# A change to a kernel

A Trainium2 kernel in raw Bass. Each change is traced through the code before it is run; then its result is given, and at the end why.

## The inputs

From the reference program:

~~~python
kernel_name = 'mk_xattn_ffn_d1_seqx_r8_5c8827'
~~~

The reference program's inputs, by name, type and shape:

~~~text
x: float32 [1, 1024, 128]
ctx_1024: float32 [1, 6404, 128]
L0_xattn_w_cq: float32 [128]
L0_xattn_b_cq: float32 []
L0_xattn_w_c: float32 [128]
L0_xattn_b_c: float32 []
L0_xattn_w_q: float32 [128]
L0_xattn_b_q: float32 []
L0_xattn_W_l: float32 [128, 512]
L0_xattn_b_l: float32 [128]
L0_ffn_wr: float32 [128, 8]
L0_ffn_br: float32 [8]
L0_ffn_w1: float32 [8, 128, 512]
L0_ffn_b1: float32 [8, 512]
L0_ffn_w2: float32 [8, 512, 128]
L0_ffn_b2: float32 [8, 128]
~~~

## The kernel

This version passes the check below. Parts that the changes do not touch are left out, as marked.

~~~python
import concourse.bass as bass
from concourse import mybir
from contextlib import ExitStack
import math
F32 = mybir.dt.float32
F16 = mybir.dt.float16
I32 = mybir.dt.int32
ACT = mybir.ActivationFunctionType
ALU = mybir.AluOpType
AX = mybir.AxisListType
P = 128
def build(nc, x, ctxT, ctx, w3, b3, wlT, b_l, wr, br, w1, b1, w2, b2, out):
    N, D = x.shape
    Q = ctx.shape[0]
    E, _, F = w1.shape
    T = N // P
# ... lines 17 to 20 left out
    FC = F // P
    CH = 512
    NCH = -(-Q // CH)
    GR = 2 * CH
    NG = -(-Q // GR)
    TW = GR // P
    TAILP = QP - (NG - 1) * GR
    QE = Q - (NG - 1) * GR
    GS = 16.0
# ... lines 30 to 41 stand in the diff
    SLOTS = 8
    PARTS = 4
    BANKS = 3
    CHUNK = 256
    def cols(k, size):
        return k * size, min((k + 1) * size, Q)
# ... lines 48 to 50 left out
    with es:
        def sb(name, shape, dt=F32):
            return es.enter_context(nc.sbuf_tensor(name, shape, dt))
        def sem(name):
            return es.enter_context(nc.semaphore(name))
        c_sb = sb("c_sb", [P, T, D])
# ... lines 57 to 59 left out
        stageT = sb("stageT", [P, Q])
        w1p = sb("w1p", [P, 2, E * F], F16)
        w2p = sb("w2p", [P, 2, E * F], F16)
# ... lines 63 to 65 left out
        S = sb("S", [P, SLOTS, GR])
# ... lines 67 to 69 left out
        PT = sb("PT", [P, 2 * QT, P], F16)
        a_sb = sb("a_sb", [P, N])
        g32 = a_sb
        idf = sb("idf", [P, P])
        ones = sb("ones", [P, P])
# ... lines 75 to 97 left out
        eb = sb("eb", [P, T])
        es1 = sb("es1", [P, 1])
# ... lines 100 to 103 left out
        wrs = sb("wrs", [P, E])
        brs = sb("brs", [P, E])
        stageN = PT[:, :, :].rearrange("p j c -> p (j c)").bitcast(F32)
        x_re = stageT[:, XRE:XRE + N].rearrange("p (t d) -> p t d", d=D)
        b12 = stageT[:, XRE + N:XRE + N + (F + D) // 2].bitcast(F16)
        pick = stageT[:, E * F:E * F + E * P // 2].bitcast(F16).rearrange("p (e w) -> p e w", w=P)
        empty = stageT[:, E * F + E * P // 2:E * F + E * P // 2 + ROW]
        before = sb("before", [P, P], F16)
        ones16 = sb("ones16", [P, P], F16)
# ... lines 113 to 119 stand in the diff
        aT, caT = qTh[:, 0:2 * N].bitcast(F32), qTh[:, 2 * N:4 * N].bitcast(F32)
        pay = qTl[:, 0:2 * T * ROW].bitcast(F32).rearrange("p (t w) -> p t w", w=ROW)
        at = [0]
        late = S[:, 3:SLOTS, :].rearrange("p s w -> p (s w)")
        def carve(n, dt=F32):
            at[0] += n
# ... lines 126 to 150 stand in the diff
        psS = [es.enter_context(nc.psum_tensor(f"psS{i}", [P, GR], F32)) for i in range(BANKS)]
        psX = es.enter_context(nc.psum_tensor("psX", [P, CH], F32))
        psO = es.enter_context(nc.psum_tensor("psO", [P, CH], F32))
        psA = [psO, psX]
# ... lines 155 to 199 left out
        eb_ready = sem("eb_ready")
        q2c_in_psum = sem("q2c_in_psum")
# ... lines 202 to 205 left out
        x2n_ready = sem("x2n_ready")
        x2T_in_psum = sem("x2T_in_psum")
        x2T_ready = sem("x2T_ready")
        router_in_psum = sem("router_in_psum")
        chosen_ready = sem("chosen_ready")
        ranks_in_psum = sem("ranks_in_psum")
        dve_chain = sem("dve_chain")
        route_consts = sem("route_consts")
# ... lines 214 to 218 left out
        slots_emptied = sem("slots_emptied")
        tokens_ready = sem("tokens_ready")
        experts_ready = sem("experts_ready")
        pos_ready = sem("pos_ready")
        rows_sent = sem("rows_sent")
        rows_landed = [sem(f"rows_landed{g}") for g in range(len(BATCHES))]
        xT_in_psum = sem("xT_in_psum")
        xT_high = sem("xT_high")
        xT_low = sem("xT_low")
        h_in_psum = sem("h_in_psum")
        h_high = sem("h_high")
        h_full = sem("h_full")
        h_low = sem("h_low")
        y_in_psum = sem("y_in_psum")
# ... lines 233 to 243 stand in the diff
        aT_psum = [psS[2][:, 0:CH], psS[2][:, CH:GR], psS[2][:, CH:GR], psO[:, 0:P]]
# ... lines 245 to 259 stand in the diff
            if pool_low(t, e):
                eng.wait_ge(low_pool_done, lows(t, e, True))
            else:
                eng.wait_ge(low_done, lows(t, e, False))
        def slot(t, e):
            return S[:, (t * (NG - 1) + e) % SLOTS, :] if e < NG - 1 else Send[:, t % 2, :]
        def bank(u, n):
            return psS[(u * NG + n) % BANKS]
# ... lines 268 to 273 left out
        def _(sp):
            sp.dma_start(x_sb[:, :, :], x.rearrange("(t p) d -> p t d", p=P)).then_inc(x_landed, 16)
            for n in range(NG):
                a, b = cols(n, GR)
                sp.dma_start(stageT[:, a:b], ctxT[:, a:b]).then_inc(qT_landed[n], 16)
# ... lines 279 to 286 left out
            sp.dma_start(wrs[:, :], wr).then_inc(late_landed, 16)
            sp.dma_start(wl[:, :, :], wlT.rearrange("(k p) o -> p k o", p=P)).then_inc(late_landed, 16)
# ... lines 289 to 292 left out
            sp.wait_ge(qTl_ready, len(DVE_LOW))
            sp.wait_ge(qTl_pool_ready, len(POOL_LOW))
            for k in range(H):
                sp.dma_start(stageT[:, k * WC:(k + 1) * WC].rearrange("p (e k d) -> p e k d", k=FC, d=D),
                             w2[k * n:(k + 1) * n].rearrange("e (k p) d -> p e k d", p=P)).then_inc(w_landed[H + k], 16)
            sp.dma_start(x_re, x.rearrange("(t p) d -> p t d", p=P)).then_inc(x_re_landed, 16)
            for r in (0, 32):
                sp.dma_start(b12f[r:r + E, 0:F], b1).then_inc(b12_landed, 16)
                sp.dma_start(b12f[r:r + E, F:F + D], b2).then_inc(b12_landed, 16)
            def transpose(t, e):
                wait_low(sp, t, e)
                if t > 0:
                    sp.wait_ge(pv_done, (t - 1) * NG + e + 1)
                else:
                    sp.wait_ge(qn_ready, e + 1)
                src, _, _, dst = piece(t, e)
                sp.dma_start_transpose(dst, src).then_inc(pT_landed[e], 16)
# ... lines 310 to 323 stand in the diff
            nc.gpsimd.memset(ones[:, :], 1.0).then_inc(consts_ready, 1)
            pool.wait_ge(consts_ready, 2)
            nc.gpsimd.affine_select(out=idf[:, :], in_=idf[:, :], compare_op=ALU.not_equal, fill=1.0, base=0,
                                    pattern=[[-1, P]], channel_multiplier=1).then_inc(consts_ready, 1)
            nc.gpsimd.memset(stageN[:, QF * D:QT * D], 0.0).then_inc(tail_zeroed, 1)
            nc.gpsimd.memset(Ptail[:, :, :], 0.0).then_inc(consts_ready, 1)
            for n in POOL_LOW:
                pool.wait_ge(qTh_ready, n + 1)
                for a in range(n * GR, (n + 1) * GR, CHUNK):
                    r = slice(a, a + CHUNK)
                    last = nc.gpsimd.tensor_tensor(qTl[:, r], stageT[:, r], qTh[:, r], ALU.subtract)
                last.then_inc(qTl_pool_ready, 1)
            for n in range(NG):
                pool.wait_ge(qnh_ready, n + 1)
                src, j0, j1 = ctx_rows(n)
                for j in range(j0, j1, 2):
                    k = min(j + 2, j1)
                    last = nc.gpsimd.tensor_tensor(qn[:, j:k, 1, :], src[:, j - j0:k - j0, :], qn[:, j:k, 0, :],
                                                   ALU.subtract)
                last.then_inc(qn_ready, 1)
            pool.wait_ge(late_gh_ready, 1)
            nc.gpsimd.tensor_tensor(gl[:, CH:N], g32[:, CH:N], gh[:, CH:N], ALU.subtract).then_inc(late_gl_ready, 1)
            step = [0]
            def then(ins):
                step[0] += 1
                ins.then_inc(route_consts, 1)
                pool.wait_ge(route_consts, step[0])
            def numbers(dst, n, pattern, base=0):
# ... lines 352 to 358 stand in the diff
                                         pattern=[[1, E], [-1, E]], channel_multiplier=0))
            then(nc.gpsimd.memset(ones16[:, :], 1.0))
            then(nc.gpsimd.affine_select(out=before[:, :], in_=ones16[:, :], compare_op=ALU.is_gt, fill=0.0, base=0,
                                         pattern=[[1, P]], channel_multiplier=-1))
            then(nc.gpsimd.iota(token[:, :], pattern=[[P, T]], base=0, channel_multiplier=1))
            def low_piece(t, e):
                pool.wait_ge(high_done, t * NG + e + 1)
                _, hi, lo, _ = piece(t, e)
                for a in range(0, GR, CHUNK):
                    r = slice(a, a + CHUNK)
                    last = nc.gpsimd.tensor_tensor(lo[:, r], slot(t, e)[:, r], hi[:, r], ALU.subtract)
                last.then_inc(low_pool_done, 1)
# ... lines 371 to 374 left out
            nc.gpsimd.tensor_tensor(b12[32:32 + E, :], b12f[32:32 + E, :], b12t[32:32 + E, :],
                                    ALU.subtract).then_inc(b12_ready, 1)
            pool.wait_ge(b12_ready, 1)
            nc.gpsimd.memset(empty[:, :], 0.0).then_inc(empty_ready, 1)
# ... lines 379 to 385 left out
            def split(n):
                parts, raw, at = (w1p, w1raw, n * WC) if n < H else (w2p, stageT, (n - H) * WC)
                src = raw[:, at:at + WC]
                pool.wait_ge(w_landed[n], 16)
                if n == H:
                    pool.wait_ge(w_low, H)
                for a in range(0, WC, CHUNK):
                    last = nc.gpsimd.tensor_copy(parts[:, 0, at + a:at + a + CHUNK], src[:, a:a + CHUNK])
                last.then_inc(w_high, 1)
                pool.wait_ge(w_high, n + 1)
                for a in range(0, WC, CHUNK):
                    last = nc.gpsimd.tensor_tensor(parts[:, 1, at + a:at + a + CHUNK], src[:, a:a + CHUNK],
                                                   parts[:, 0, at + a:at + a + CHUNK], ALU.subtract)
                last.then_inc(w_low, 1)
            low_piece(1, 3)
            pool.wait_ge(x_re_landed, 16)
            pool.wait_ge(late_landed, 16 * NLATE)
# ... lines 403 to 423 stand in the diff
                                        oob_is_err=False).then_inc(y_landed, 16)
            pool.wait_ge(y_landed, 16 * NB)
        @block.scalar
        def _(act):
            act.dma_start(vecs[:, 0:3], w3).then_inc(small_landed, 16)
            act.dma_start(b3s[:, :], b3.rearrange("(p o) -> p o", o=1)).then_inc(small_landed, 16)
            def deviation(n, t0, t1):
                act.wait_ge(var_ready, n)
                nc.scalar.activation(sc1[:, t0:t1], sc2[:, t0:t1], ACT.Sqrt).then_inc(sqrt_ready, 1)
# ... lines 433 to 435 left out
            for n in range(NG):
# ... lines 437 to 440 left out
                nc.scalar.copy(qTh[:, a:b], stageT[:, a:b]).then_inc(qTh_ready, 1)
# ... lines 442 to 455 left out
            nc.scalar.copy(gh[:, CH:N], g32[:, CH:N]).then_inc(late_gh_ready, 1)
# ... lines 457 to 461 left out
            def high(t, e):
# ... lines 463 to 470 left out
                _, hi, _, _ = piece(t, e)
                nc.scalar.copy(hi, slot(t, e)).then_inc(high_done, 1)
            for t in range(T):
# ... lines 474 to 488 stand in the diff
                nc.scalar.copy(xTp[:, 0, s0:s1, :], psXT[g % 2][:, 0:(s1 - s0) * P].rearrange("p (b w) -> p b w", w=P))\
                    .then_inc(xT_high, 1)
            def hidden(b):
                i = b % RING
                act.wait_ge(h_in_psum, b + 1)
                if b >= RING:
                    act.wait_ge(y_in_psum, b - RING + 1)
# ... lines 496 to 505 stand in the diff
        def _(dve):
            chain = [0]
            def link(ins):
                chain[0] += 1
                ins.then_inc(dve_chain, 1)
                dve.wait_ge(dve_chain, chain[0])
            norms = [0]
            def statistics(src, t0, t1):
                for t in range(t0, t1):
                    last = nc.vector.bn_stats(out=st[:, t, :], in_=src[:, t, :])
                link(last)
                for t in range(t0, t1):
                    last = nc.vector.bn_aggr(out=mv[:, t, :], in_=st[:, t, :])
                link(last)
            def normalise(src, dst, t0, t1, done):
                r = slice(t0, t1)
                nc.vector.tensor_scalar(sc2[:, r], mv[:, r, 1], EPS, None, ALU.add).then_inc(var_ready, 1)
                norms[0] += 1
                dve.wait_ge(sqrt_ready, norms[0])
                link(nc.vector.reciprocal(rstd[:, r], sc1[:, r]))
                link(nc.vector.tensor_tensor(sc1[:, r], rstd[:, r], rstd[:, r], ALU.mult))
                link(nc.vector.tensor_tensor(sc1[:, r], sc1[:, r], sc2[:, r], ALU.mult))
                link(nc.vector.tensor_scalar(sc1[:, r], sc1[:, r], -0.5, 1.5, ALU.mult, ALU.add))
                link(nc.vector.tensor_tensor(rstd[:, r], rstd[:, r], sc1[:, r], ALU.mult))
                for t in range(t0, t1):
                    nc.vector.tensor_scalar(dst[:, t, :], src[:, t, :], mv[:, t, 0:1], rstd[:, t:t + 1],
                                            ALU.subtract, ALU.mult).then_inc(done, 1)
# ... lines 533 to 570 left out
            def low(t, e):
                if pool_low(t, e):
                    return
                dve.wait_ge(high_done, t * NG + e + 1)
                _, hi, lo, _ = piece(t, e)
                nc.vector.tensor_tensor(lo, slot(t, e), hi, ALU.subtract).then_inc(low_done, 1)
            def attended(t):
                acc = psA[t % 2]
                nc.vector.tensor_reduce(out=Ls[:, :], in_=Lp[:, t * NG:(t + 1) * NG], axis=AX.X,
                                        op=ALU.add).then_inc(o_small, 1)
                dve.wait_ge(o_small, 3 * t + 1)
                nc.vector.reciprocal(Li[:, :], Ls[:, :]).then_inc(o_small, 1)
                dve.wait_ge(o_small, 3 * t + 2)
                dve.wait_ge(pv_done, (t + 1) * NG)
                nc.vector.tensor_scalar(otmp[:, :], acc[:, 0:D], Li[:, :], None, ALU.mult).then_inc(o_small, 1)
                dve.wait_ge(o_small, 3 * t + 3)
                nc.vector.scalar_tensor_tensor(out=a_sb[:, t * D:(t + 1) * D], in0=acc[:, D:2 * D],
                                               scalar=Li[:, :], in1=otmp[:, :], op0=ALU.mult,
                                               op1=ALU.add).then_inc(o_out, 1)
# ... lines 590 to 596 left out
            for u in range(1, T):
# ... lines 598 to 606 left out
                if u == 1:
                    dve.wait_ge(row_term_in_psum, 1)
                    nc.vector.tensor_copy(row_term[:, :], psX[:, 0:T]).then_inc(row_term_ready, 1)
            low(T - 2, NG - 1)
            def transposed(g):
                t0, t1 = TURNS[g]
# ... lines 613 to 615 left out
                link(nc.vector.tensor_copy(aT[:, a:b], aT_psum[g][:, 0:b - a]))
                nc.vector.tensor_tensor(caT[:, a:b], aT[:, a:b], cT[:, a:b], ALU.mult).then_inc(caT_ready, 1)
            def residual(g):
                dve.wait_ge(x_re_ready, 1)
                t0, t1 = GROUPS[g]
                dve.wait_ge(z_in_psum, g + 1)
                dve.wait_ge(scores_in_psum, T * NG)
# ... lines 623 to 698 stand in the diff
                s0, s1 = BATCHES[g]
                dve.wait_ge(xT_high, g + 1)
                nc.vector.tensor_tensor(xTp[:, 1, s0:s1, :],
                                        psXT[g % 2][:, 0:(s1 - s0) * P].rearrange("p (b w) -> p b w", w=P),
                                        xTp[:, 0, s0:s1, :], ALU.subtract).then_inc(xT_low, 1)
            def hidden_low(b):
                i = b % RING
                dve.wait_ge(h_full, b + 1)
# ... lines 707 to 731 stand in the diff
            def turn_c(h):
                for t in range(h * H, (h + 1) * H):
                    pe.wait_ge(c_ready, t + 1)
                    last = nc.tensor.transpose(cT_psum[h][:, (t - h * H) * P:(t - h * H + 1) * P], c_sb[:, t, :],
                                               idf[:, :])
                last.then_inc(cT_in_psum, 1)
            turn_c(0)
            def scores(u, c):
                a, b = cols(c, CH)
# ... lines 741 to 743 left out
                dst = bank(u, n)[:, (c % 2) * CH:(c % 2) * CH + b - a]
# ... lines 745 to 747 left out
                last = nc.tensor.matmul(dst, g_l, qTh[:, a:b], start=False, stop=True)
                if c % 2 == 1 or c == NCH - 1:
                    last.then_inc(scores_in_psum, 1)
# ... lines 751 to 794 left out
            def turn_a(g):
                t0, t1 = TURNS[g]
                pe.wait_ge(o_out, t1)
                if g == 2:
                    pe.wait_ge(caT_ready, 2)
                for t in range(t0, t1):
                    last = nc.tensor.transpose(aT_psum[g][:, (t - t0) * P:(t - t0 + 1) * P],
                                               a_sb[:, t * D:(t + 1) * D], idf[:, :])
                last.then_inc(aT_in_psum, 1)
            def linear_a(g):
                t0, t1 = TURNS[g]
# ... lines 806 to 809 left out
                for t in range(t0, t1):
                    k = t // H if t < T - 1 else 2
                    dst = z_psum[k][:, (t - GROUPS[k][0]) * D:(t - GROUPS[k][0] + 1) * D]
                    r = slice(t * P, (t + 1) * P)
                    nc.tensor.matmul(dst, aT[:, r], wl[:, 1, :], start=(t == GROUPS[k][0]), stop=False,
                                     skip_group_check=True)
                    nc.tensor.matmul(dst, caT[:, r], wl[:, 2, :], start=False, stop=False, skip_group_check=True)
            def linear_c(g):
                t0, t1 = GROUPS[g]
                pe.wait_ge(wc2_ready, 1)
                for t in range(t0, t1):
# ... lines 821 to 944 stand in the diff
    import concourse.bacc as _bacc
    from concourse import mybir as _mybir
    from concourse.bass_utils import run_bass_kernel_spmd as _run
    a = {k: _np.asarray(v) for k, v in inputs.items()}
    arrays = {
# ... lines 950 to 952 left out
        "in_w3": _np.stack([a["L0_xattn_w_cq"], a["L0_xattn_w_q"], a["L0_xattn_w_c"]], axis=1),
# ... lines 954 to 971 left out
~~~

## The check

Each version is built for the chip and then run in the instruction-level simulator with its race detector on. The run must end, and the outputs must be finite and agree with the reference within bounds. A version can fail by a data race, a semaphore race, a deadlock, NaN or inf, wrong values, a read of memory that it has not written, or a refusal by the build. The simulator fills memory that was never written with NaN and refuses most reads of bytes that still belong to an earlier tile.

## Change 1, to the kernel above

~~~diff
--- before.py
+++ after.py
@@ -30,12 +30,15 @@
     LIFT = 14 * math.log(2.0)
     EPS = 1e-5
     WC = E * F // (T // 2)
-    NB = T + E - 1
+    TA = T - 1
+    NB = TA + E - 1
+    NBLK = E + NB
     ROUTE_CONSTS = 17
     NSMALL, NLATE = 2, 4
     ROW = 2 * D + 1
     NOWHERE = 1 << 20
     RING = 3
+    FILLS = -(-NB // RING)
     BATCHES = ((0, 3), (3, 7), (7, 11), (11, NB))
     XRE = E * F + (F + D) + (F + D) // 2
     AHEAD = 5
@@ -113,7 +116,7 @@
         iota_e = sb("iota_e", [P, E])
         ints = sb("ints", [P, NB * E], I32)
         w1raw = w2p[:, :, :].rearrange("p a n -> p (a n)").bitcast(F32)
-        kedge = sb("kedge", [P, E, T])
+        kedge = sb("kedge", [P, E, TA])
         slot_no = sb("slot_no", [P, NB, E])
         tri = sb("tri", [P, E, E])
         token = sb("token", [P, T], I32)
@@ -126,25 +129,28 @@
             got = late[:, at[0] - n:at[0]]
             return got.bitcast(dt) if dt != F32 else got
         rows = carve(NB * ROW).rearrange("p (b w) -> p b w", w=ROW)
-        more = carve(E * T).rearrange("p (a b) -> p a b", b=T)
-        rank = carve(T * E).rearrange("p (a b) -> p a b", b=E)
+        more = carve(E * TA).rearrange("p (a b) -> p a b", b=TA)
+        below = carve(E * E).rearrange("p (a b) -> p a b", b=E)
+        rank = carve(TA * E).rearrange("p (a b) -> p a b", b=E)
         rsc = carve(T * E).rearrange("p (a b) -> p a b", b=E)
         cand = carve(T * E).rearrange("p (a b) -> p a b", b=E)
+        mask = carve(E)
         past = carve(NB * E).rearrange("p (a b) -> p a b", b=E)
-        oneh = carve(T * E // 2, F16).rearrange("p (a b) -> p a b", b=E)
+        oneh = carve(TA * E // 2, F16).rearrange("p (a b) -> p a b", b=E)
         nblk, sblk, eblk = carve(E), carve(E), carve(E)
-        posf, rmx, bexpf = carve(T), carve(T), carve(NB)
-        pos, bexp = carve(T, I32), carve(NB, I32)
+        posf, rmx, bexpf = carve(TA), carve(T), carve(NB)
+        pos, bexp = carve(TA, I32), carve(NB, I32)
         parts_ring = Phl[:, :, :, :].rearrange("p r a w -> p (r a w)")
         hp = parts_ring[:, 0:RING * 2 * F].rearrange("p (r a f) -> p r a f", r=RING, a=2)
         x2n = pay[:, :, 0:D]
         x1 = pay[:, :, D:2 * D]
         x2T = S[:, 0, :]
         hf = parts_ring[:, RING * 2 * F:RING * 4 * F].bitcast(F32).rearrange("p (r f) -> p r f", f=F)
-        xTp = S[:, 1:3, :].rearrange("p r w -> p (r w)")[:, 0:NB * P].bitcast(F16)\
+        xTp = S[:, 1:3, :].rearrange("p r w -> p (r w)")[:, 0:(NB + 1) * P].bitcast(F16)\
             .rearrange("p (a b w) -> p a b w", a=2, w=P)
         yf = stageT[:, 0:NB * D].rearrange("p (b d) -> p b d", d=D)
         yt = stageT[:, NB * D:(NB + RING) * D].rearrange("p (r d) -> p r d", d=D)
+        y7 = stageT[:, (NB + RING) * D:(NB + RING + E) * D].rearrange("p (e d) -> p e d", d=D)
         x_sb = S[:, SLOTS - 1, :].rearrange("p (t d) -> p t d", d=D)
         b12f = stageT[0:40, E * F:E * F + F + D]
         b12t = stageT[0:40, E * F + F + D:E * F + F + D + (F + D) // 2].bitcast(F16)
@@ -233,11 +239,19 @@
         y_part = sem("y_part")
         y_ready = sem("y_ready")
         y_landed = sem("y_landed")
+        x7T_in_psum = sem("x7T_in_psum")
+        x7T_ready = sem("x7T_ready")
+        x7T_high = sem("x7T_high")
+        x7T_low = sem("x7T_low")
+        router7_in_psum = sem("router7_in_psum")
+        mask_ready = sem("mask_ready")
+        out7_landed = sem("out7_landed")
         xs = nc.dram_tensor("rows_by_expert", [NB * P, ROW], F32).ap()
         block = es.enter_context(nc.Block())
         psH = [psS[i][:, 0:CH] for i in range(RING)]
         psY = [psS[i][:, CH:CH + 2 * D] for i in range(RING)]
         psXT = [psX, psO]
+        X_TURN = [E - 1, E + 1] + [E + s0 - 3 for s0, _ in BATCHES[2:]]
         H = T // 2
         GROUPS = ((0, H), (H, T - 1), (T - 1, T))
         TURNS = ((0, H), (H, T - 2), (T - 2, T - 1), (T - 1, T))
@@ -245,15 +259,16 @@
         z_psum = [psS[0][:, 0:CH], psS[1][:, 0:CH], psO[:, P:P + D]]
         x2T_psum = [psS[2][:, 0:CH], psS[2][:, CH:GR]]
         cT_psum = [psO, psX]
-        router_psum = psS[0][:, CH:CH + T * E]
-        rank_psum, count_psum = psS[0][:, 0:T * E], psS[1][:, 0:E]
+        router_psum = psS[0][:, CH:CH + TA * E]
+        rank_psum, count_psum = psS[0][:, 0:TA * E], psS[1][:, 0:E]
+        x7T_psum, router7_psum = psO[:, 2 * P:3 * P], psX[:, 0:E]
         POOL_LOW = (0, 2, 5)
         DVE_LOW = [n for n in range(NG) if n not in POOL_LOW]
         def ctx_rows(n):
             j0, j1 = n * 8, min(n * 8 + 8, QT)
             return stageN[:, j0 * D:j1 * D].rearrange("p (j d) -> p j d", d=D), j0, j1
         def pool_low(t, e):
-            return e == 3 and 0 < t < T - 1
+            return e == 3 and 0 < t < T - 1 or e in (1, 4) and t == T - 1
         def lows(t, e, mine):
             return sum(pool_low(u, n) == mine for u in range(t + 1) for n in range(NG) if (u, n) <= (t, e))
         def wait_low(eng, t, e):
@@ -310,14 +325,19 @@
             for t in range(T):
                 for e in range(NG):
                     transpose(t, e)
-                    if e == 5 and 1 <= t <= NB // RING:
+                    if e == 5 and 1 <= t <= FILLS:
                         sp.wait_ge(empty_ready, 2)
-                        sp.dma_start(xs[(t - 1) * RING * P:t * RING * P, :].rearrange("(k p) w -> p k w", p=P),
-                                     empty[:, :].unsqueeze(1).broadcast_to([P, RING, ROW])).then_inc(slots_emptied, 16)
-            sp.wait_ge(rows_sent, 16 * T)
+                        k0, k1 = (t - 1) * RING, min(t * RING, NB)
+                        sp.dma_start(xs[k0 * P:k1 * P, :].rearrange("(k p) w -> p k w", p=P),
+                                     empty[:, :].unsqueeze(1).broadcast_to([P, k1 - k0, ROW]))\
+                            .then_inc(slots_emptied, 16)
+            sp.wait_ge(rows_sent, 16 * TA)
             for g, (s0, s1) in enumerate(BATCHES):
                 sp.dma_start(rows[:, s0:s1, :],
                              xs[s0 * P:s1 * P, :].rearrange("(b p) w -> p b w", p=P)).then_inc(rows_landed[g], 16)
+            sp.wait_ge(y_ready, E)
+            sp.dma_start(out[TA * P:N, :], y7[:, E - 1, :]).then_inc(out7_landed, 16)
+            sp.wait_ge(out7_landed, 16)
         @block.gpsimd
         def _(pool):
             nc.gpsimd.memset(idf[:, :], 0.0).then_inc(consts_ready, 1)
@@ -352,7 +372,7 @@
                 then(nc.gpsimd.iota(ints[:, 0:n], pattern=pattern, base=base, channel_multiplier=0))
                 then(nc.gpsimd.tensor_copy(dst, ints[:, 0:n]))
             numbers(iota_e[:, :], E, [[1, E]])
-            numbers(kedge[:, :, :].rearrange("p e k -> p (e k)"), E * T, [[0, E], [P, T]])
+            numbers(kedge[:, :, :].rearrange("p e k -> p (e k)"), E * TA, [[0, E], [P, TA]])
             numbers(slot_no[:, :, :].rearrange("p b e -> p (b e)"), NB * E, [[P, NB], [0, E]])
             then(nc.gpsimd.memset(tri[:, :, :], float(P)))
             then(nc.gpsimd.affine_select(out=tri[:, :, :], in_=tri[:, :, :], compare_op=ALU.is_gt, fill=0.0, base=0,
@@ -403,21 +423,24 @@
             nc.gpsimd.tensor_tensor(x_re, x_re, blr[:, :].unsqueeze(1).broadcast_to([P, T, D]),
                                     ALU.add).then_inc(x_re_ready, 1)
             split(0)
+            splits = {2: (1,), 3: (2, 3), 4: (4,), 5: (5, 6), 6: (7,)}
             for t in range(2, T - 1):
                 low_piece(t, 3)
-                split(t - 1)
-            split(T - 2)
-            split(T - 1)
-            pool.wait_ge(x2n_ready, T)
-            nc.gpsimd.tensor_copy(pay[:, :, 2 * D:ROW].bitcast(I32), token[:, :].unsqueeze(2)).then_inc(tokens_ready, 1)
+                for n in splits[t]:
+                    split(n)
+            low_piece(T - 1, 1)
+            low_piece(T - 1, 4)
+            pool.wait_ge(x2n_ready, TA)
+            nc.gpsimd.tensor_copy(pay[:, 0:TA, 2 * D:ROW].bitcast(I32),
+                                  token[:, 0:TA].unsqueeze(2)).then_inc(tokens_ready, 1)
             pool.wait_ge(tokens_ready, 1)
-            pool.wait_ge(slots_emptied, 16 * (NB // RING))
+            pool.wait_ge(slots_emptied, 16 * FILLS)
             pool.wait_ge(pos_ready, 1)
-            for t in range(T):
+            for t in range(TA):
                 pool.indirect_dma_start(out=xs, out_offset=bass.IndirectOffsetOnAxis(ap=pos[:, t:t + 1], axis=0),
                                         in_=pay[:, t, :], in_offset=None).then_inc(rows_sent, 16)
             for b in range(NB):
-                pool.wait_ge(y_ready, b + 1)
+                pool.wait_ge(y_ready, E + b + 1)
                 pool.indirect_dma_start(out=out, out_offset=bass.IndirectOffsetOnAxis(
                                             ap=rows[:, b, 2 * D:ROW].bitcast(I32), axis=0),
                                         in_=yf[:, b, :], in_offset=None, bounds_check=N - 1,
@@ -474,15 +497,22 @@
                 for e in range(NG):
                     exp_piece(t, e)
                     high(t, e)
-                    if t == T - 1 and e == 2:
+                    if t == T - 1 and e == 1:
                         act.wait_ge(nM_ready, 1)
                         nc.scalar.activation(eb[:, :], Mrow[:, :], ACT.Exp, bias=nM[:, :],
                                              accum_out=es1[:, :]).then_inc(eb_ready, 1)
             act.wait_ge(eb_ready, 1)
             nc.scalar.activation(warm[:, 1:2], es1[:, :], ACT.Sqrt)
-            deviation(3, 0, H)
-            deviation(4, H, T)
+            deviation(3, 0, TA)
+            for g, (a, b) in enumerate(((0, H), (H, TA))):
+                act.wait_ge(x2T_in_psum, g + 1)
+                nc.scalar.copy(x2T[:, a * P:b * P], x2T_psum[g][:, 0:(b - a) * P]).then_inc(x2T_ready, 1)
+            deviation(4, TA, T)
             nc.scalar.activation(warm[:, 2:3], es1[:, :], ACT.Gelu)
+            act.wait_ge(x7T_in_psum, 1)
+            nc.scalar.copy(xTp[:, 0, NB, :], x7T_psum).then_inc(x7T_high, 1)
+            act.wait_ge(x7T_low, 1)
+            nc.scalar.copy(x2T[:, TA * P:N], x7T_psum).then_inc(x7T_ready, 1)
             def x_high(g):
                 s0, s1 = BATCHES[g]
                 act.wait_ge(xT_in_psum, g + 1)
@@ -496,10 +526,9 @@
                     act.wait_ge(h_low, b - RING + 1)
                 nc.scalar.activation(hp[:, i, 0, :], psH[i], ACT.Gelu).then_inc(h_high, 1)
                 nc.scalar.activation(hf[:, i, :], psH[i], ACT.Gelu).then_inc(h_full, 1)
-            x_high(0)
-            for b in range(NB):
+            for b in range(NBLK):
                 for g, (s0, _) in enumerate(BATCHES):
-                    if g and b == max(s0 - 3, 0):
+                    if b == X_TURN[g]:
                         x_high(g)
                 hidden(b)
         @block.vector
@@ -623,76 +652,75 @@
                 link(nc.vector.tensor_tensor(x1[:, t0:t1, :],
                                              z_psum[g][:, 0:(t1 - t0) * D].rearrange("p (t d) -> p t d", d=D),
                                              x_re[:, t0:t1, :], ALU.add))
-            def router_operand(h):
-                dve.wait_ge(x2T_in_psum, h + 1)
-                nc.vector.tensor_copy(x2T[:, h * H * P:(h + 1) * H * P], x2T_psum[h][:, :]).then_inc(x2T_ready, 1)
-            attended(T - 3)
             dve.wait_ge(max_parts, T)
             dve.wait_ge(row_term_ready, 1)
             link(nc.vector.tensor_tensor(Mrow[:, :], mx[:, :], row_term[:, :], ALU.add))
             nc.vector.tensor_reduce(out=m1[:, :], in_=Mrow[:, :], axis=AX.X, op=ALU.max).then_inc(m1_ready, 1)
+            attended(T - 3)
             low(T - 1, 0)
             dve.wait_ge(m1T_in_psum, 1)
             nc.vector.tensor_reduce(out=m2[:, :], in_=psS[1][0:1, 0:P], axis=AX.X, op=ALU.max).then_inc(m2_ready, 1)
             transposed(0)
-            low(T - 1, 1)
             dve.wait_ge(top_in_psum, 1)
             nc.vector.tensor_scalar(nM[:, :], psS[0][:, CH:CH + 1], -1.0, None, ALU.mult).then_inc(nM_ready, 1)
+            low(T - 1, 2)
             transposed(1)
-            low(T - 1, 2)
+            attended(T - 2)
             low(T - 1, 3)
-            attended(T - 2)
-            low(T - 1, 4)
             dve.wait_ge(q2c_in_psum, 1)
             link(nc.vector.reciprocal(Bi[:, :], psS[1][:, CH:CH + 1]))
             link(nc.vector.tensor_tensor(q2c[:, :], psS[0][:, CH:CH + 1], Bi[:, :], ALU.mult))
             dve.wait_ge(late_landed, 16 * NLATE)
             nc.vector.scalar_tensor_tensor(out=wc2[:, :], in0=wl[:, 3, :], scalar=q2c[:, :], in1=wl[:, 0, :],
                                            op0=ALU.mult, op1=ALU.add).then_inc(wc2_ready, 1)
-            low(T - 1, 5)
             transposed(2)
-            low(T - 1, 6)
             residual(0)
             statistics(x1, 0, H)
-            normalise(x1, x2n, 0, H, x2n_ready)
+            low(T - 1, 5)
+            low(T - 1, 6)
             residual(1)
-            statistics(x1, H, T - 1)
+            statistics(x1, H, TA)
+            normalise(x1, x2n, 0, TA, x2n_ready)
             attended(T - 1)
             transposed(3)
-            router_operand(0)
+            iob = iota_e[:, :].unsqueeze(1)
+            def best(logits, t0, t1):
+                n, r = t1 - t0, slice(t0, t1)
+                io = iob.broadcast_to([P, n, E])
+                link(nc.vector.tensor_tensor(rsc[:, r, :], logits.rearrange("p (t e) -> p t e", e=E),
+                                             brs[:, :].unsqueeze(1).broadcast_to([P, n, E]), ALU.add))
+                link(nc.vector.tensor_reduce(out=rmx[:, r], in_=rsc[:, r, :], axis=AX.X, op=ALU.max))
+                link(nc.vector.tensor_tensor(cand[:, r, :], rsc[:, r, :],
+                                             rmx[:, r].unsqueeze(2).broadcast_to([P, n, E]), ALU.is_lt))
+                link(nc.vector.scalar_tensor_tensor(out=cand[:, r, :], in0=cand[:, r, :], scalar=float(E), in1=io,
+                                                    op0=ALU.mult, op1=ALU.add))
+                link(nc.vector.tensor_reduce(out=rmx[:, r], in_=cand[:, r, :], axis=AX.X, op=ALU.min))
+                return io, rmx[:, r].unsqueeze(2).broadcast_to([P, n, E])
+            dve.wait_ge(route_consts, ROUTE_CONSTS)
+            dve.wait_ge(router_in_psum, 1)
+            io, first = best(router_psum, 0, TA)
+            nc.vector.tensor_tensor(oneh[:, :, :], io, first, ALU.is_equal).then_inc(chosen_ready, 1)
             residual(2)
-            statistics(x1, T - 1, T)
-            normalise(x1, x2n, H, T, x2n_ready)
-            router_operand(1)
-            dve.wait_ge(router_in_psum, 1)
-            link(nc.vector.tensor_tensor(rsc[:, :, :], router_psum.rearrange("p (t e) -> p t e", e=E),
-                                         brs[:, :].unsqueeze(1).broadcast_to([P, T, E]), ALU.add))
-            link(nc.vector.tensor_reduce(out=rmx[:, :], in_=rsc[:, :, :], axis=AX.X, op=ALU.max))
-            link(nc.vector.tensor_tensor(cand[:, :, :], rsc[:, :, :],
-                                         rmx[:, :].unsqueeze(2).broadcast_to([P, T, E]), ALU.is_lt))
-            dve.wait_ge(route_consts, ROUTE_CONSTS)
-            iob = iota_e[:, :].unsqueeze(1).broadcast_to([P, T, E])
-            link(nc.vector.scalar_tensor_tensor(out=cand[:, :, :], in0=cand[:, :, :], scalar=float(E), in1=iob,
-                                                op0=ALU.mult, op1=ALU.add))
-            link(nc.vector.tensor_reduce(out=rmx[:, :], in_=cand[:, :, :], axis=AX.X, op=ALU.min))
-            nc.vector.tensor_tensor(oneh[:, :, :], iob, rmx[:, :].unsqueeze(2).broadcast_to([P, T, E]),
-                                    ALU.is_equal).then_inc(chosen_ready, 1)
+            statistics(x1, TA, T)
             dve.wait_ge(ranks_in_psum, 1)
-            link(nc.vector.tensor_tensor(more[:, :, :], count_psum.unsqueeze(2).broadcast_to([P, E, T]),
+            link(nc.vector.tensor_tensor(more[:, :, :], count_psum.unsqueeze(2).broadcast_to([P, E, TA]),
                                          kedge[:, :, :], ALU.is_gt))
             link(nc.vector.tensor_reduce(out=nblk[:, :], in_=more[:, :, :], axis=AX.X, op=ALU.add))
-            link(nc.vector.tensor_tensor(more[:, :, :], tri[:, :, :],
+            link(nc.vector.tensor_tensor(below[:, :, :], tri[:, :, :],
                                          nblk[:, :].unsqueeze(1).broadcast_to([P, E, E]), ALU.mult))
-            link(nc.vector.tensor_reduce(out=sblk[:, :], in_=more[:, :, :], axis=AX.X, op=ALU.add))
+            link(nc.vector.tensor_reduce(out=sblk[:, :], in_=below[:, :, :], axis=AX.X, op=ALU.add))
             link(nc.vector.tensor_tensor(rank[:, :, :], rank_psum.rearrange("p (t e) -> p t e", e=E),
-                                         sblk[:, :].unsqueeze(1).broadcast_to([P, T, E]), ALU.add))
+                                         sblk[:, :].unsqueeze(1).broadcast_to([P, TA, E]), ALU.add))
             link(nc.vector.tensor_tensor(rank[:, :, :], rank[:, :, :], oneh[:, :, :], ALU.mult))
             link(nc.vector.tensor_reduce(out=posf[:, :], in_=rank[:, :, :], axis=AX.X, op=ALU.add))
             nc.vector.tensor_copy(pos[:, :], posf[:, :]).then_inc(pos_ready, 1)
+            normalise(x1, x2n, TA, T, x2n_ready)
             link(nc.vector.scalar_tensor_tensor(out=eblk[:, :], in0=nblk[:, :], scalar=float(P), in1=sblk[:, :],
                                                 op0=ALU.mult, op1=ALU.add))
             link(nc.vector.tensor_tensor(past[:, :, :], eblk[:, :].unsqueeze(1).broadcast_to([P, NB, E]),
                                          slot_no[:, :, :], ALU.is_le))
+            dve.wait_ge(x7T_high, 1)
+            nc.vector.tensor_tensor(xTp[:, 1, NB, :], x7T_psum, xTp[:, 0, NB, :], ALU.subtract).then_inc(x7T_low, 1)
             link(nc.vector.tensor_reduce(out=bexpf[:, :], in_=past[:, :, :], axis=AX.X, op=ALU.add))
             nc.vector.tensor_scalar(bexp[:, :], bexpf[:, :], float(E - 1), None, ALU.min).then_inc(experts_ready, 1)
             def x_low(g):
@@ -707,25 +735,39 @@
                 nc.vector.tensor_tensor(hp[:, i, 1, :], hf[:, i, :], hp[:, i, 0, :], ALU.subtract).then_inc(h_low, 1)
             def finish_half(b):
                 dve.wait_ge(y_in_psum, b + 1)
-                nc.vector.tensor_tensor(yt[:, b % RING, :], psY[b % RING][:, D:2 * D], rows[:, b, D:2 * D],
-                                        ALU.add).then_inc(y_part, 1)
+                half, t = psY[b % RING][:, D:2 * D], yt[:, b % RING, :]
+                if b >= E:
+                    nc.vector.tensor_tensor(t, half, rows[:, b - E, D:2 * D], ALU.add).then_inc(y_part, 1)
+                    return
+                dve.wait_ge(mask_ready, 1)
+                dve.wait_ge(y_ready, b)
+                nc.vector.scalar_tensor_tensor(out=t, in0=half, scalar=mask[:, b:b + 1],
+                                               in1=x1[:, TA, :] if b == 0 else y7[:, b - 1, :],
+                                               op0=ALU.mult, op1=ALU.add).then_inc(y_part, 1)
             def finish(b):
                 dve.wait_ge(y_in_psum, b + 1)
                 dve.wait_ge(y_part, b + 1)
-                nc.vector.tensor_tensor(yf[:, b, :], psY[b % RING][:, 0:D], yt[:, b % RING, :],
-                                        ALU.add).then_inc(y_ready, 1)
-            x_low(0)
-            for b in range(NB):
+                half, t = psY[b % RING][:, 0:D], yt[:, b % RING, :]
+                if b >= E:
+                    nc.vector.tensor_tensor(yf[:, b - E, :], half, t, ALU.add).then_inc(y_ready, 1)
+                    return
+                nc.vector.scalar_tensor_tensor(out=y7[:, b, :], in0=half, scalar=mask[:, b:b + 1], in1=t,
+                                               op0=ALU.mult, op1=ALU.add).then_inc(y_ready, 1)
+            for b in range(NBLK):
                 for g, (s0, _) in enumerate(BATCHES):
-                    if g and b == max(s0 - 3, 0):
+                    if b == X_TURN[g]:
                         x_low(g)
                 if b >= 1:
                     finish_half(b - 1)
                 hidden_low(b)
                 if b >= 1:
                     finish(b - 1)
-            finish_half(NB - 1)
-            finish(NB - 1)
+                if b == 0:
+                    dve.wait_ge(router7_in_psum, 1)
+                    io, first = best(router7_psum, TA, T)
+                    nc.vector.tensor_tensor(mask[:, :].unsqueeze(1), io, first, ALU.is_equal).then_inc(mask_ready, 1)
+            finish_half(NBLK - 1)
+            finish(NBLK - 1)
         @block.tensor
         def _(pe):
             pe.wait_ge(consts_ready, 3)
@@ -821,124 +863,143 @@
                     last = nc.tensor.matmul(z_psum[g][:, (t - t0) * D:(t - t0 + 1) * D], cT[:, t * P:(t + 1) * P],
                                             wc2[:, :], start=False, stop=(t == t1 - 1), skip_group_check=True)
                 last.then_inc(z_in_psum, 1)
-            def turn_x2(h):
-                pe.wait_ge(x2n_ready, (h + 1) * H)
-                for t in range(h * H, (h + 1) * H):
-                    last = nc.tensor.transpose(x2T_psum[h][:, (t - h * H) * P:(t - h * H + 1) * P], x2n[:, t, :],
-                                               idf[:, :])
-                last.then_inc(x2T_in_psum, 1)
-            def router(h):
-                pe.wait_ge(x2T_ready, h + 1)
-                for t in range(h * H, (h + 1) * H):
-                    last = nc.tensor.matmul(router_psum[:, t * E:(t + 1) * E], x2T[:, t * P:(t + 1) * P], wrs[:, :],
-                                            start=True, stop=True)
-                if h == 1:
-                    last.then_inc(router_in_psum, 1)
+            def turn_x2():
+                pe.wait_ge(x2n_ready, TA)
+                for g, (t0, t1) in enumerate(((0, H), (H, TA))):
+                    for t in range(t0, t1):
+                        last = nc.tensor.transpose(x2T_psum[g][:, (t - t0) * P:(t - t0 + 1) * P], x2n[:, t, :],
+                                                   idf[:, :])
+                    last.then_inc(x2T_in_psum, 1)
+            def router():
+                for g, (t0, t1) in enumerate(((0, H), (H, TA))):
+                    pe.wait_ge(x2T_ready, g + 1)
+                    for t in range(t0, t1):
+                        last = nc.tensor.matmul(router_psum[:, t * E:(t + 1) * E], x2T[:, t * P:(t + 1) * P],
+                                                wrs[:, :], start=True, stop=True)
+                last.then_inc(router_in_psum, 1)
+            def mean_context():
+                pe.wait_ge(eb_ready, 1)
+                for t in range(T):
+                    nc.tensor.matmul(psS[0][:, CH:CH + 1], c_sb[:, t, :], eb[:, t:t + 1],
+                                     start=(t == 0), stop=(t == T - 1))
+                nc.tensor.matmul(psS[1][:, CH:CH + 1], ones[:, :], es1[:, :], start=True, stop=True)\
+                    .then_inc(q2c_in_psum, 1)
+            weighted(T - 2, 2)
             pe.wait_ge(scores_out, T * NG)
             turn_a(0)
-            turn_a(1)
             pe.wait_ge(m1_ready, 1)
             nc.tensor.transpose(psS[1][0:1, 0:P], m1[:, :], idf[:, :]).then_inc(m1T_in_psum, 1)
-            weighted(T - 2, 2)
             weighted(T - 2, 3)
+            turn_a(1)
             pe.wait_ge(m2_ready, 1)
             nc.tensor.matmul(psS[0][:, CH:CH + 1], ones[0:1, :], m2[:, :], start=True, stop=True)\
                 .then_inc(top_in_psum, 1)
             weighted(T - 2, 4)
+            weighted(T - 2, 5)
             linear_a(0)
-            weighted(T - 2, 5)
+            weighted(T - 2, 6)
+            mean_context()
             linear_a(1)
-            weighted(T - 2, 6)
-            pe.wait_ge(eb_ready, 1)
-            for t in range(T):
-                nc.tensor.matmul(psS[0][:, CH:CH + 1], c_sb[:, t, :], eb[:, t:t + 1], start=(t == 0), stop=(t == T - 1))
-            nc.tensor.matmul(psS[1][:, CH:CH + 1], ones[:, :], es1[:, :], start=True, stop=True)\
-                .then_inc(q2c_in_psum, 1)
             weighted(T - 1, 0)
-            weighted(T - 1, 1)
             turn_a(2)
             linear_c(0)
-            weighted(T - 1, 2)
-            weighted(T - 1, 3)
+            weighted(T - 1, 1)
             linear_a(2)
             linear_c(1)
-            for e in (4, 5, 6):
+            for e in range(2, NG):
                 weighted(T - 1, e)
-            turn_x2(0)
+            turn_x2()
             turn_a(3)
+            router()
             linear_a(3)
             linear_c(2)
-            router(0)
-            turn_x2(1)
-            router(1)
             pe.wait_ge(chosen_ready, 1)
             nc.tensor.matmul(rank_psum, before[:, :], oneh[:, :, :].rearrange("p t e -> p (t e)"),
                              start=True, stop=False, skip_group_check=True)
-            for t in range(T - 1):
-                nc.tensor.matmul(rank_psum[:, (t + 1) * E:T * E], ones16[:, :],
-                                 oneh[:, t, :].unsqueeze(1).broadcast_to([P, T - 1 - t, E]),
-                                 start=False, stop=(t == T - 2), skip_group_check=True)
-            for t in range(T):
-                last = nc.tensor.matmul(count_psum, ones16[:, :], oneh[:, t, :], start=(t == 0), stop=(t == T - 1))
+            for t in range(TA - 1):
+                nc.tensor.matmul(rank_psum[:, (t + 1) * E:TA * E], ones16[:, :],
+                                 oneh[:, t, :].unsqueeze(1).broadcast_to([P, TA - 1 - t, E]),
+                                 start=False, stop=(t == TA - 2), skip_group_check=True)
+            for t in range(TA):
+                last = nc.tensor.matmul(count_psum, ones16[:, :], oneh[:, t, :], start=(t == 0), stop=(t == TA - 1))
             last.then_inc(ranks_in_psum, 1)
+            pe.wait_ge(x2n_ready, T)
+            nc.tensor.transpose(x7T_psum, x2n[:, TA, :], idf[:, :]).then_inc(x7T_in_psum, 1)
+            def router_last():
+                pe.wait_ge(x7T_ready, 1)
+                nc.tensor.matmul(router7_psum, x2T[:, TA * P:N], wrs[:, :], start=True, stop=True)\
+                    .then_inc(router7_in_psum, 1)
             def turn(g):
                 s0, s1 = BATCHES[g]
                 pe.wait_ge(rows_landed[g], 16)
+                if g == 0:
+                    pe.wait_ge(mask_ready, 1)
                 if g >= 2:
                     pe.wait_ge(xT_low, g - 1)
                 for b in range(s0, s1):
                     last = nc.tensor.transpose(psXT[g % 2][:, (b - s0) * P:(b - s0 + 1) * P], rows[:, b, 0:D], idf[:, :])
                 last.then_inc(xT_in_psum, 1)
             expert_reg = [pe.alloc_register(f"expert{j}") for j in range(NB)]
+            def where(first, size):
+                return slice(first, first + size) if isinstance(first, int) else bass.ds(first, size)
             def up(b):
-                i, e = b % RING, ex[b]
-                g = [s0 <= b < s1 for s0, s1 in BATCHES].index(True)
-                pe.wait_ge(xT_low, g + 1)
+                i, j = b % RING, b - E if b >= E else NB
+                if b >= E:
+                    e = ex[b - E]
+                    g = [s0 <= j < s1 for s0, s1 in BATCHES].index(True)
+                    pe.wait_ge(xT_low, g + 1)
+                else:
+                    e = b
+                    pe.wait_ge(x7T_low, 1)
                 if b >= RING:
                     pe.wait_ge(h_full, b - RING + 1)
                 for f in range(FC):
                     dst = psH[i][:, f * P:(f + 1) * P]
-                    w_h, w_l = (w1p[:, a, bass.ds(e * F + f * P, P)] for a in range(2))
-                    nc.tensor.matmul(dst, w_h, xTp[:, 0, b, :], start=True, stop=False)
-                    nc.tensor.matmul(dst, w_h, xTp[:, 1, b, :], start=False, stop=False)
-                    nc.tensor.matmul(dst, w_l, xTp[:, 0, b, :], start=False, stop=False)
+                    w_h, w_l = (w1p[:, a, where(e * F + f * P, P)] for a in range(2))
+                    nc.tensor.matmul(dst, w_h, xTp[:, 0, j, :], start=True, stop=False)
+                    nc.tensor.matmul(dst, w_h, xTp[:, 1, j, :], start=False, stop=False)
+                    nc.tensor.matmul(dst, w_l, xTp[:, 0, j, :], start=False, stop=False)
                     last = nc.tensor.matmul(dst, b12[:, f * P:(f + 1) * P],
-                                            pick[:, bass.ds(e, 1), :].rearrange("p o w -> p (o w)"),
+                                            pick[:, where(e, 1), :].rearrange("p o w -> p (o w)"),
                                             start=False, stop=True)
                 last.then_inc(h_in_psum, 1)
             def down(b):
-                i, e = b % RING, ex[b]
+                i, e = b % RING, ex[b - E] if b >= E else b
                 if b >= RING:
                     pe.wait_ge(y_ready, b - RING + 1)
                 pe.wait_ge(h_high, b + 1)
                 for f in range(FC):
                     nc.tensor.matmul(psY[i].rearrange("p (a d) -> p a d", a=2), hp[:, i, 0, f * P:(f + 1) * P],
-                                     w2p[:, :, bass.ds(e * F + f * P, P)],
+                                     w2p[:, :, where(e * F + f * P, P)],
                                      start=(f == 0), stop=False, skip_group_check=True)
-                nc.tensor.matmul(psY[i][:, 0:D], pick[:, bass.ds(e, 1), :].rearrange("p o w -> p (o w)"),
+                nc.tensor.matmul(psY[i][:, 0:D], pick[:, where(e, 1), :].rearrange("p o w -> p (o w)"),
                                  b12[:, F:F + D], start=False, stop=False, skip_group_check=True)
                 pe.wait_ge(h_low, b + 1)
                 for f in range(FC):
                     last = nc.tensor.matmul(psY[i][:, 0:D], hp[:, i, 1, f * P:(f + 1) * P],
-                                            w2p[:, 0, bass.ds(e * F + f * P, P)],
+                                            w2p[:, 0, where(e * F + f * P, P)],
                                             start=False, stop=(f == FC - 1), skip_group_check=True)
                 last.then_inc(y_in_psum, 1)
             pe.wait_ge(b12_ready, 1)
             pe.wait_ge(route_consts, ROUTE_CONSTS)
             pe.wait_ge(w_low, T)
-            pe.wait_ge(experts_ready, 1)
-            pe.reg_load(expert_reg, bexp[0:1, :])
-            ex = [pe.snap(r, min_val=0, max_val=E - 1) for r in expert_reg]
-            turn(0)
             up(0)
-            turn(1)
+            router_last()
             up(1)
-            for b in range(NB):
+            for b in range(NBLK):
+                if b == E - 4:
+                    pe.wait_ge(experts_ready, 1)
+                    pe.reg_load(expert_reg, bexp[0:1, :])
+                    ex = [pe.snap(r, min_val=0, max_val=E - 1) for r in expert_reg]
+                if b == E - 2:
+                    turn(0)
                 for g, (s0, _) in enumerate(BATCHES):
-                    if g >= 2 and b == s0 - 5:
+                    if g >= 2 and b == E + s0 - 5:
                         turn(g)
-                if b + 2 < NB:
+                if b + 2 < NBLK:
                     up(b + 2)
+                if b == E - 2:
+                    turn(1)
                 down(b)
 def kernel(**inputs):
     import numpy as _np
~~~

### Trace

1. The diff, hunk by hunk:
- Constants: TA, NB = TA+E-1, NBLK, FILLS.
- Buffers: `kedge` shrinks. The carve of `late` gains `below` and `mask`. `xTp` gets block NB. `y7` is laid on `stageT`.
- Seven semaphores and X_TURN are added. PSUM views: `router_psum`, `rank_psum`, `x7T_psum` (psO), `router7_psum` (psX).
- `pool_low` gains (7,1) and (7,4).
- SP: fills by k0:k1, `rows_sent` 16*TA, a direct store of `out[TA*P:N]`.
- Pool: new split schedule, TA scatters, `y_ready` offset E.
- ACT: `eb` at e==1, x2T copies, x7T copies, NBLK hidden blocks.
- DVE: reordered tail, `best`, masked finishes.
- PE: reordered tail, `router_last`, static experts for b<E, late `reg_load`.

2. Sizes. The old `more` [E,T] held an [E,E] product, so E = T = 8. Splits 0..7 and `psH` read as F columns give H=4, F=512, WC=1024, N=1024, D=128, NG=7. Hence TA=7, NB=14, NBLK=22, ROW=257.

3. Does the carve fit in slots 3..7 (5120 words)? rows 3598, more 56, below 64, rank 56, rsc 64, cand 64, mask 8, past 112, oneh 28, three blocks 24, posf/rmx/bexpf 29, pos/bexp 21: 4124. It fits. `xTp` takes 15*128 = 1920 of 2048 words. `y7` occupies stageT 2176..3200, below `pick` at 4096. Those bytes held raw w2, whose last reads precede PE's `pe.wait_ge(w_low, T)`; finish(0) comes after `y_in_psum` 1, hence after that.

4. Are 14 blocks enough? 896 tokens over 8 experts need at most 7+7 = 14. `kedge` tests count > 128k for k=0..6, maximum count 896. `ints` holds 112 words. The `then` count is unchanged. The fills cover 0-3, 3-6, 6-9, 9-12, 12-14 and both sides use FILLS = 5.

5. Pool lows. Pool runs (1..6,3), then (7,1), (7,4); `lows(...,True)` gives 7 and 8. DVE runs (7,0),(7,2),(7,3),(7,5),(7,6), in count order. Splits: 0, then 1; 2,3; 4; 5,6; 7: every one once. Slot 6 is read by Pool for (7,4) and later overwritten by `rsc` on DVE. Is that ordered? Pool low, SP transpose, PE weighted(7,4), router, `dve.wait_ge(router_in_psum, 1)`: yes, assuming weighted waits on `pT_landed` in left-out lines.

6. Can the tail deadlock? ACT after high(7,1) waits nM. DVE reaches nM through attended(5), low(7,0), m1T, transposed(0), top. PE gives m1T before weighted(6,3), then turn_a(1), which needs only attended(5), then top. low(7,2), which needs ACT beyond the nM wait, now follows nM. attended(6) needs weighted(6,6), preceded by linear_a(0), which needs transposed(0) and nM, both before attended(6) on DVE. q2c needs `eb_ready`, given at e==1. residual(0) needs linear_c(0), behind weighted(7,0) and turn_a(2), both independent of low(7,5). residual(1) needs weighted(7,1) and linear_a(2), available. No cycle shows.

7. Next stretch. DVE normalises seven tiles; ACT deviation(3) serves it. PE turn_x2 fills psS[2]; its second bank was last read by transposed(2), earlier on DVE. ACT reads bank one while PE writes bank two; different banks do not collide. turn_a(3) needs attended(7), whose weighted pieces precede it. DVE waits for router after transposed(3); router follows turn_a(3) on PE. deviation(4) pairs with the later normalise, after both x2T copies, neither of which needs that normalise.

8. PSUM in psO: z_psum[2] is read in residual(2), before `x2n_ready` T, after which PE writes x7T. ACT reads, DVE waits `x7T_high` and reads, ACT waits `x7T_low` and reads again: never together. psX: turn(0) waits `mask_ready`, after DVE's reads of router7. turn(1) writes all of psO after `router_last` waited for `x7T_ready`. Rank and count banks become psH[0], psH[1]; up(0) waits `x7T_low`, issued after DVE's linked reads of both. psH[2] follows router's wait on `x2T_ready` 2. Same-bank access by two engines would be an error per the Trainium skill's PSUM page, and none is found.

9. Expert loop, first trips. PE: up(0), router_last, up(1), up(2), down(0). DVE b=0: hidden_low(0), then mask. b=1: finish_half(0) has `mask_ready` and `y_ready` 0, in1 `x1[:, TA, :]`; finish(0) writes y7[0]. b=2: finish_half(1) waits `y_ready` 1, so y7[0] is complete. `mask` lies in carved bytes written before the first read, with a wait. At most one PSUM input each.

10. Middle trips. X_TURN = [7, 9, 12, 16]. PE b=4 loads the registers; `ex` is first read at up(8), b=6. turn(0) precedes up(8), which waits `xT_low` 1. DVE reaches x_low(0) at b=7 after finish(5), needing down(5), done; ACT reaches x_high(0) after hidden(6), from up(6) at b=4. Good. turn(1) comes before down(6); x_low(1) at 9 serves up(11) at PE b=9, needing only down(7). turn(2) at b=10, x_low(2) at 12, used by up(15) at 13. turn(3) at b=14, waits `xT_low` 2; x_low(3) at 16, used by up(19) at 17. Last: DVE finishes block 21 outside the loop; Pool waits up to 8+13+1 = 22, the final `y_ready`.

11. yt reuse by finish_half(b), b>=E, has no own `y_ready` wait. down(b) waits `y_ready` b-2, so finish(b-3) is complete before `y_in_psum` b+1. Closed.

12. Value of the last tile: x1 plus, per expert, mask times both halves of psY, bias included through `pick`. The mask is one-hot with the lowest index on ties, as for the other tiles. SP stores y7[:, 7] after `y_ready` 8.

13. Is the SP store ordered with Pool's scatters into `out`? No wait joins them. Rows 896..1023 go only to SP; scattered tokens come from `token[:, 0:TA]`, at most 895, and filler rows are dropped by the bounds check if `empty` holds NOWHERE (its fill is left out). The bytes are disjoint. Only a detector that counts each scatter as touching all of `out` would object, and the printed lines do not settle that.

14. Weighing: no cycle, shared bank, unwritten read or short count was found. The riskiest new access is the reuse of psX and psO by turn(0) and turn(1), closed by `pe.wait_ge(mask_ready, 1)` and `pe.wait_ge(x7T_ready, 1)`. Residual risk lies in the unordered stores to `out` and the left-out waits. The forecast is a pass.

Verdict before the run: it passes the check (chance of passing: 77 in 100).

### Result

The version passed the check. It also gave the right result on a Trainium2 chip.

## Why change 1 passed

A near version failed with a data race:

~~~text
PsumBankConflict: PSUM bank conflict (core 0): DVE READ(psO) and the earlier Activation READ(psO) both use PSUM bank 7, partitions 0-31, and nothing orders them: the earlier instruction is Activation instruction #144 and engine DVE is only synchronized with Activation instructions through #143.
Prior Instruction I-875 : ACT TensorCopy out=[dt.float32@S_set+896:[[8192, 128], [1, 128]]] in=[dt.float32@psO_set+256:[[512, 128], [1, 128]]]  update:S[x7T_ready]++1
[cut]
~~~

From that version to this one:

~~~diff
--- before.py
+++ after.py
@@ -512,4 +512,5 @@
             act.wait_ge(x7T_in_psum, 1)
             nc.scalar.copy(xTp[:, 0, NB, :], x7T_psum).then_inc(x7T_high, 1)
+            act.wait_ge(x7T_low, 1)
             nc.scalar.copy(x2T[:, TA * P:N], x7T_psum).then_inc(x7T_ready, 1)
             def x_high(g):
~~~

The tightest new place is psO columns 256 to 383, `x7T_psum`, which PE writes and both ACT and DVE read. ACT's first copy raises `x7T_high`. DVE waits for that, reads the same columns for the subtract into `xTp[:, 1, NB, :]` and raises `x7T_low`. ACT then reads them again for `x2T[:, TA * P:N]`. The line `act.wait_ge(x7T_low, 1)` puts that second ACT read after DVE's read.

The near version lacks only this line. Its message names the pair: the earlier ACT copy, `in=` at psO offset 256 and `out=` at `S_set+896` (7 * 128, the last x2T tile), updating `x7T_ready`, against a DVE read of psO. DVE was synchronized with ACT only through #143, likely the first copy and its `x7T_high`; the copy at fault is #144.

The rule is in the message and on the Trainium skill's PSUM page: two engines must not access one bank and quadrant together, and two reads collide as well. The near version on a chip: not run.

PE's later write of psO in turn(1) is also covered: `pe.wait_ge(x7T_ready, 1)` in `router_last` comes first, and through the added wait `x7T_ready` implies that DVE's read is over too.

The trace in hindsight. The forecast was right. Step 8 decided it: "ACT reads, DVE waits `x7T_high` and reads, ACT waits `x7T_low` and reads again: never together" is exactly the order that the near version loses. The recount agrees: 4124 of 5120 words in step 3, 14 blocks in step 4, X_TURN [7, 9, 12, 16] in step 10 and a final `y_ready` of 22. The pass settles step 13 for the checker: the SP store and the scatters into `out` were not reported. Step 5 assumed the `pT_landed` waits in left-out lines, and step 13 left the fill of `empty` open; the result agrees with both but the lines stay unprinted. Step 14 ranked turn(0) and turn(1) as riskiest, above the ACT reread.

To carry over. When a change has two engines split one PSUM result into a high and a low part and one of them reads the source again, check that the second read waits for the other engine's read, since two reads of one bank and quadrant also collide.
